# A change to a kernel

A Trainium2 kernel in raw Bass. Each change is traced through the code before it is run; then its result is given, and at the end why.

## The inputs

From the reference program:

~~~python
kernel_name = 'mk_xattn_seq_d1_seqx_r4_ef9d15'
~~~

The reference program's inputs, by name, type and shape:

~~~text
x: float32 [4, 512, 512]
ctx_2048: float32 [4, 64, 512]
L0_xattn_ln1_scale: float32 [512]
L0_xattn_ln1_offset: float32 [512]
L0_xattn_wq1: float32 [512, 2048]
L0_xattn_bq1: float32 [2048]
L0_xattn_wk1: float32 [512, 2048]
L0_xattn_bk1: float32 [2048]
L0_xattn_wv1: float32 [512, 2048]
L0_xattn_bv1: float32 [2048]
L0_xattn_wo1: float32 [2048, 512]
L0_xattn_bo1: float32 [512]
L0_xattn_bias_k1: float32 [1, 1, 16, 128]
L0_xattn_bias_v1: float32 [1, 1, 16, 128]
L0_xattn_ln2_scale: float32 [512]
L0_xattn_ln2_offset: float32 [512]
L0_xattn_wq2: float32 [512, 2048]
L0_xattn_bq2: float32 [2048]
L0_xattn_wk2: float32 [512, 2048]
L0_xattn_bk2: float32 [2048]
L0_xattn_wv2: float32 [512, 2048]
L0_xattn_bv2: float32 [2048]
L0_xattn_wo2: float32 [2048, 512]
L0_xattn_bo2: float32 [512]
L0_xattn_bias_k2: float32 [1, 1, 16, 128]
L0_xattn_bias_v2: float32 [1, 1, 16, 128]
L0_xattn_ln_mlp_scale: float32 [512]
L0_xattn_ln_mlp_offset: float32 [512]
L0_xattn_w_fc1: float32 [512, 2048]
L0_xattn_b_fc1: float32 [2048]
L0_xattn_w_fc2: float32 [2048, 512]
L0_xattn_b_fc2: float32 [512]
~~~

## The kernel

This version passes the check below. Parts that the changes do not touch are left out, as marked.

~~~python
import concourse.bass as bass
from concourse import mybir
from contextlib import ExitStack
F32 = mybir.dt.float32
F16 = mybir.dt.float16
U32 = mybir.dt.uint32
ALU = mybir.AluOpType
ACT = mybir.ActivationFunctionType
AX = mybir.AxisListType
RMAX = bass.bass_isa.ReduceOp.max
P = 128
B, Q, S, D, H, K, F = 4, 512, 64, 512, 16, 128, 2048
LAYERS = 2
C = D // P
TPB = Q // P
T = B * TPB
HS = H * S
BS = B * S
J = H // 2
G = 2
GH = H // G
FC = F // P
BLK = 512
EPS = 1e-5
QK_SCALE = float(K) ** -0.5
TOP = 2.0 ** 14
XTOP = 2.0 ** 11
LN_MAX = 23.0
EXP_MASK = 0x7F800000
WPARTS = 4
WB = FC // WPARTS
MLP_AHEAD = 3
W1_AT, W1_OUT = 8, 6
W2_AT, W2_OUT = 2, 0
VW_BANKS = 6
V_BQ, V_BK, V_BV, V_BIASK, V_BIASV, V_LNS = 0, H, 2 * H, 3 * H, 4 * H, 5 * H
# ... lines 37 to 43 left out
def program(nc, x_d, ctx_d, w_d, vec_d, rows_d, w12_d, y_d):
    with ExitStack() as ctx:
        def sb(name, shape, dt=F32):
            return ctx.enter_context(nc.sbuf_tensor(name, shape, dt))
        def sem(name):
            return ctx.enter_context(nc.semaphore(name))
# ... lines 50 to 57 left out
        hT = sb("hT", [P, 2, 2 * C, P], F16)
        xh = sb("xh", [P, D])
        xs = sb("xs", [P, 2, D], F16)
        crow = sb("crow", [P, D])
        vec = sb("vec", [P, V_ALL])
        kvb = sb("kvb", [P, LAYERS, 2, H])
        bq = sb("bq", [P, H])
        ones = sb("ones", [P, 1])
        neg_half = sb("neg_half", [P, 1])
        stats = sb("stats", [P, 6])
# ... lines 68 to 73 stand in the diff
        tot = sb("tot", [P, 2, H])
        mx = sb("mx", [P, 2, H])
        mw = sb("mw", [P, FC])
        lm = sb("lm", [P, 24])
        gm = sb("gm", [P, 24])
        msc = sb("msc", [P, G, C])
        up = sb("up", [P, 8])
# ... lines 81 to 85 left out
        UP_M, UP_VW, UP_H, UP_W1, UP_W2, UP_G = 0, 2, 3, 4, 5, 6
        def gm_layer(l):
            return 8 + 8 * l
        m16 = mreg[:].rearrange("p h n -> p (h n)").bitcast(F16).rearrange(
            "p (h b c a s) -> p h b c a s", h=H, b=B, c=C, a=2)
        mblk = mreg[:].rearrange("p h (u n) -> p (h u) n", u=2)
        mblk16 = mreg[:].rearrange("p h n -> p (h n)").bitcast(F16).rearrange("p (k a n) -> p k a n", a=2, n=BLK)
        v16 = vreg[:].rearrange("p b j n -> p (b j n)").bitcast(F16).rearrange(
            "p (b j a n) -> p b j a n", b=B, j=J, a=2)
        vblk = vreg[:].rearrange("p b j n -> p (b j) n")
        vblk16 = vreg[:].rearrange("p b j n -> p (b j n)").bitcast(F16).rearrange("p (k a n) -> p k a n", a=2, n=BLK)
        cT = ls[:, 0].rearrange("p (c s) -> p c s", c=C)
        look = ls[:, 1].rearrange("p (s n) -> p s n", s=2)
        ctemp = ph[:].rearrange("p a n -> p (a n)").bitcast(F32).rearrange("p (s n) -> p s n", s=2)
        orow = qk_bias[:, 0, GH * S:]
        qk_flat = qk_bias[:].rearrange("p b n -> p (b n)")
# ... lines 102 to 107 stand in the diff
            return mreg[:, h, 0:BLK]
        def wqv_at(h):
# ... lines 110 to 114 left out
        def mlp_rows_at(b):
            flat = vblk16[:, 0:4] if b == 0 else mblk16[:, W2_AT + FC + 4 * (b - 1):W2_AT + FC + 4 * b]
            return flat.rearrange("p k a n -> p (k a n)").rearrange("p (q e t) -> p q e t", q=TPB, e=2 * C)
        pairs = [ctx.enter_context(nc.psum_tensor(f"pair{s}", [P, 2 * BLK], F32)) for s in range(2)]
        kvp = [ctx.enter_context(nc.psum_tensor(f"kvp{s}", [P, BLK], F32)) for s in range(2)]
        acc = [ctx.enter_context(nc.psum_tensor(f"acc{s}", [P, BLK], F32)) for s in range(2)]
# ... lines 121 to 124 left out
        s_row = sem("s_row")
        s_mrow = sem("s_mrow")
        s_x = [sem(f"s_x{b}") for b in range(B)]
        s_wk = [sem(f"s_wk{j}") for j in range(J)]
        s_wq = [sem(f"s_wq{j}") for j in range(J)]
        s_wv = [sem(f"s_wv{j}") for j in range(J)]
        s_wo = [sem(f"s_wo{j}") for j in range(J)]
        s_w1 = [sem(f"s_w1_{k}") for k in range(WPARTS)]
        s_w2 = [sem(f"s_w2_{k}") for k in range(WPARTS)]
        s_look = [sem(f"s_look{k}") for k in range(2)]
        s_hT = [sem(f"s_hT{k}") for k in range(2)]
        s_hm = [sem(f"s_hm{b}") for b in range(B)]
# ... lines 137 to 148 left out
        s_lookmag = sem("s_lookmag")
# ... lines 150 to 154 left out
        s_mhi = sem("s_mhi")
        s_mlo = sem("s_mlo")
# ... lines 157 to 159 left out
        s_crow = sem("s_crow")
# ... lines 161 to 164 left out
        s_bn = sem("s_bn")
        s_mv = sem("s_mv")
# ... lines 167 to 174 stand in the diff
        s_ls = sem("s_ls")
        s_top = sem("s_top")
# ... lines 177 to 185 left out
        s_plo = sem("s_plo")
        s_pv = sem("s_pv")
        s_xc = sem("s_xc")
        s_xr = sem("s_xr")
        s_mlpsc = sem("s_mlpsc")
        s_whi = sem("s_whi")
        s_wlo = sem("s_wlo")
# ... lines 193 to 197 left out
        s_fc2 = sem("s_fc2")
        s_y = sem("s_y")
# ... lines 200 to 217 stand in the diff
        def _(sp):
            x_v = x_d.rearrange("(i p) d -> p i d", p=P)
# ... lines 220 to 222 left out
            def load_wk(l, j):
                sp.dma_start(mreg[:, 2 * j:2 * j + 2, 0:BLK], w_src(l, WK, j)).then_inc(s_wk[j], 16)
# ... lines 225 to 231 stand in the diff
            def load_x(b):
# ... lines 233 to 248 stand in the diff
                    sp.wait_ge(s_pv, n - 1)
                sp.dma_start_transpose(pt_hi[:, n % 2], ph[:, 0]).then_inc(s_pthi[n % 2], 16)
            def turn_lo(n):
                sp.wait_ge(s_plo, n + 1)
                if n >= 1:
                    sp.wait_ge(s_pv, n)
                sp.dma_start_transpose(pt_lo[:], ph[:, 1]).then_inc(s_ptlo, 16)
# ... lines 256 to 264 left out
            load_wq(0, J - 1)
            sp.wait_ge(s_acc0, 1)
            sp.dma_start(crow[0:1, :], rows_d[R_BO:R_BO + 1, :]).then_inc(s_row, 16)
            load_x(0)
            for j in range(J):
# ... lines 270 to 287 stand in the diff
                        turn_rows(base + i + 2)
                    if last:
                        if i == 6:
# ... lines 291 to 311 stand in the diff
                            sp.wait_ge(s_ls, 2 * (base + 2 * TPB))
                            load_orow(l + 1)
                        if i >= 8:
                            load_wk(l + 1, i - 8)
                        if i >= 9:
                            sp.wait_ge(s_pv, base + 2 * TPB)
                            load_wq(l + 1, i - 9)
                if not last:
# ... lines 320 to 323 left out
                    sp.dma_start(crow[0:1, :], rows_d[R_BO + l + 1:R_BO + l + 2, :]).then_inc(s_row, 16)
                    sp.wait_ge(s_pv, base + T)
                    for j in range(J):
                        load_wo(l + 1, j)
# ... lines 328 to 342 stand in the diff
                    sp.dma_start(y_v[:, i, :], x[:, i, :]).then_inc(s_out, 16)
            sp.wait_ge(s_out, 16 * T)
        @block.gpsimd
        def _(pool):
# ... lines 347 to 349 left out
            def all_max(count, at, cols):
                pool.wait_ge(s_lm, count)
                g.partition_all_reduce(gm[:, at:at + cols], lm[:, at:at + cols], P, RMAX).then_inc(s_gm, 1)
            def rstd_of(n):
                pool.wait_ge(s_mv, n + 1)
                g.tensor_scalar(ve[:], mv[:, 1:2], EPS, XTOP ** -2, ALU.add, ALU.mult).then_inc(s_ve, 1)
                pool.wait_ge(s_ve, n + 1)
                pool.wait_ge(s_const, 1)
                g.tensor_tensor(rstd[:], ve[:], neg_half[:], ALU.pow).then_inc(s_rstd, 1)
# ... lines 359 to 377 stand in the diff
                g.tensor_tensor(v, v, tot[:, n % 2, :].unsqueeze(2).to_broadcast([P, H, S]), ALU.mult).then_inc(s_prob, 1)
            def crow_part(l, h):
                pool.wait_ge(s_wo[h // 2], 16 * (l + 1))
                o = l * V_LAYER + V_BIASV + h
                g.tensor_scalar(ctemp[:, h % 2], wo_at(h), vec[:, o:o + 1], 1.0, ALU.mult, ALU.mult).then_inc(s_ctemp, 1)
                pool.wait_ge(s_ctemp, H * l + h + 1)
                if h:
                    pool.wait_ge(s_csum, H * l + h)
# ... lines 386 to 397 stand in the diff
                    pool.wait_ge(s_xc, base)
                g.memset(crow[:], 0.0).then_inc(s_acc0, 1)
# ... lines 400 to 402 left out
                all_max(3 + 3 * l, gm_layer(l) + 2, 2)
                if l:
# ... lines 405 to 419 stand in the diff
                normalise(base)
                rows_lo(base + 3)
                rstd_of(base + 4)
                normalise(base + 1)
# ... lines 424 to 477 stand in the diff
            def kv_evict(l, phase, j):
                u = pair_no(l, phase, j)
                act.wait_ge(s_kvmm, u + 1)
                for hh in range(2):
                    h = 2 * j + hh
                    dst = v_at(h) if phase else k_at(h)
                    last = a.activation(dst, kvp[j % 2][:, hh * BS:(hh + 1) * BS], ACT.Identity,
                                        bias=kvb[:, l, phase, h:h + 1])
                last.then_inc(s_kv, 1)
            def m_head(l, h):
                n = H * l + h
                act.wait_ge(s_qkbmm, n + 1)
                if h == GH:
                    act.wait_ge(s_bq, H * (l + 1))
                a.activation(qk_bias[:, :, h * S:(h + 1) * S], acc[h % 2][:, 0:BS].rearrange("p (b s) -> p b s", b=B),
                             ACT.Copy, scale=QK_SCALE).then_inc(s_qkb, 1)
                act.wait_ge(s_mmm, n + 1)
                act.wait_ge(s_msc, G * l + h // GH + 1)
                for c in range(C):
# ... lines 497 to 518 stand in the diff
                    act.wait_ge(s_vwmm, k + 1 if b == 0 else B * (J * l + j + 1))
                    a.activation(v16[:, b, j, 0], vw_bank[(B * j + b) % VW_BANKS], ACT.Copy,
                                 scale=up[:, UP_VW:UP_VW + 1]).then_inc(s_vhi, 1)
# ... lines 522 to 527 left out
            def probs_hi(n):
                act.wait_ge(s_prob, n + 1)
                if n:
                    act.wait_ge(s_pthi[(n - 1) % 2], 16 * ((n - 1) // 2 + 1))
                a.activation(ph[:, 0], ls[:, n % 2], ACT.Copy, scale=TOP).then_inc(s_phi, 1)
            for l in range(LAYERS):
# ... lines 534 to 536 left out
                for j in range(J):
# ... lines 538 to 570 stand in the diff
                for i in range(2, T):
                    probs_hi(base + i - 1)
                    exps(base + i)
# ... lines 574 to 598 stand in the diff
            chained = [0]
            mags = [0]
            def link(instruction):
                chained[0] += 1
                instruction.then_inc(s_dve, 1)
                dve.wait_ge(s_dve, chained[0])
# ... lines 605 to 631 left out
            def m_scale(l, grp):
                at = gm_layer(l) + 2 * grp
                dve.wait_ge(s_gm, 2 + 3 * l + grp)
                link(v.tensor_scalar(bound[:, 0:1], gm[:, at:at + 1], gm[:, at + 1:at + 2], bound[:, 1 + l:2 + l],
                                     ALU.mult, ALU.mult))
                power(bound[:, 0:1], UP_M + grp)
                o = l * V_LAYER + V_LNS
                v.tensor_scalar(msc[:, grp], vec[:, o:o + C], up[:, UP_M + grp:UP_M + grp + 1], None,
                                ALU.mult).then_inc(s_msc, 1)
                dve.wait_ge(s_msc, G * l + grp + 1)
                link(v.tensor_scalar(dn_l[:, grp:grp + 1], dn[:, UP_M + grp:UP_M + grp + 1], QK_SCALE / XTOP, None,
# ... lines 643 to 655 stand in the diff
                                apply_absolute_value=True).then_inc(s_lookmag, 1)
            def row_stats(n):
                if n < T:
                    dve.wait_ge(s_x[n // TPB], 16)
                else:
                    dve.wait_ge(s_xr, n - T + 1)
                v.bn_stats(stats[:], x[:, n % T, :]).then_inc(s_bn, 1)
                dve.wait_ge(s_bn, n + 1)
                v.bn_aggr(mv[:], stats[:]).then_inc(s_mv, 1)
            def norm_rows(n):
                dve.wait_ge(s_rstd, n + 1)
                if n:
# ... lines 668 to 673 stand in the diff
                    dve.wait_ge(s_vhi, k + 1)
                    v.scalar_tensor_tensor(v16[:, b, j, 1], vw_bank[(B * j + b) % VW_BANKS], up[:, UP_VW:UP_VW + 1],
                                           v16[:, b, j, 0], ALU.mult, ALU.subtract).then_inc(s_vlo, 1)
            def tile_top(n):
                slot = n % 2
                b = n % T // TPB
                for grp in range(G):
                    at = slice(grp * BLK, (grp + 1) * BLK)
# ... lines 682 to 704 left out
            def probs_lo(n):
                dve.wait_ge(s_phi, n + 1)
                if n:
                    dve.wait_ge(s_ptlo, 16 * n)
                v.scalar_tensor_tensor(ph[:, 1], ls[:, n % 2], TOP, ph[:, 0], ALU.mult,
                                       ALU.subtract).then_inc(s_plo, 1)
            def tile_out(n):
                dve.wait_ge(s_pv, n + 1)
                dve.wait_ge(s_xc, n + 1)
                v.scalar_tensor_tensor(x[:, n % T, :], acc[n % 2][:], dn_vw[:, 0:1], x[:, n % T, :],
                                       ALU.mult, ALU.add).then_inc(s_xr, 1)
            def w_lo(k):
                landed, src, dst, col = w_block(k)
                dve.wait_ge(s_whi, k + 1)
                v.scalar_tensor_tensor(dst[:, 1], src, up[:, col:col + 1], dst[:, 0], ALU.mult,
                                       ALU.subtract).then_inc(s_wlo, 1)
# ... lines 721 to 734 left out
            for l in range(LAYERS):
                base = T * l
                last_layer = l == LAYERS - 1
                for j in range(J):
# ... lines 739 to 745 left out
                    if l and j == 3:
# ... lines 747 to 774 stand in the diff
                dve.wait_ge(s_lookmag, FC * (l + 1))
                at = gm_layer(l) + 4
                v.tensor_reduce(lm[:, at:at + 1], mx[:, 0, 0:J], AX.X, ALU.max)
                v.tensor_reduce(lm[:, at + 1:at + 2], mx[:, 1], AX.X, ALU.max)
# ... lines 779 to 794 stand in the diff
                row_stats(base + 4)
                vw_lo(l, 3)
                tile_sums(base + 1)
# ... lines 798 to 803 stand in the diff
                        norm_rows(base + i + 2)
# ... lines 805 to 828 stand in the diff
                        power(gm[:, gm_layer(l) + 6:gm_layer(l) + 7], col)
                        if last_layer:
                            link(v.tensor_tensor(dn_f[:, 1:2], dn[:, UP_W2:UP_W2 + 1], dn[:, UP_G:UP_G + 1], ALU.mult))
                        else:
                            at = gm_layer(l) + 6
                            link(v.tensor_scalar(bound[:, 4:5], gm[:, at:at + 1], bound[:, 3:4], float(D),
                                                 ALU.mult, ALU.mult))
# ... lines 836 to 868 stand in the diff
        def _(pe):
# ... lines 870 to 882 left out
            def m_head(l, h):
# ... lines 884 to 888 left out
                elif l:
# ... lines 890 to 901 stand in the diff
            def vw_pair(l, j):
                pe.wait_ge(s_wo[j], 16 * (l + 1))
                pe.wait_ge(s_kv, pair_no(l, 1, j) + 1)
                for b in range(B):
# ... lines 906 to 914 left out
                    for par in range(2):
                        last = t_.matmul(vw_bank[k % VW_BANKS][par * S:(par + 1) * S, :],
                                         v_at(2 * j + par)[:, b * S:(b + 1) * S], wo_at(2 * j + par),
                                         start=True, stop=True)
                    last.then_inc(s_vwmm, 1)
            def logits(n):
                l, i = divmod(n, T)
                b = i // TPB
# ... lines 923 to 929 stand in the diff
                    pe.wait_ge(s_ls, 2 * (n - 1))
                for grp in range(G):
                    for c in range(C):
                        for half, mhalf in ((0, 0), (0, 1), (1, 0)):
                            last = t_.matmul(pairs[slot][:, grp * BLK:(grp + 1) * BLK], hT[:, slot, half * C + c, :],
# ... lines 935 to 937 left out
            def attend(n):
# ... lines 939 to 947 left out
                for half, vhalves in ((0, (0, 1)), (1, (0,))):
                    if half:
                        pe.wait_ge(s_ptlo, 16 * (n + 1))
                    for j in range(J):
                        for vhalf in vhalves:
                            last = t_.matmul(acc[slot][:], pt_lo[:, j, :] if half else pt_hi[:, slot, j, :],
                                             v16[:, b, j, vhalf], start=(j == 0 and half + vhalf == 0),
                                             stop=(j == J - 1 and half == 1))
                last.then_inc(s_pv, 1)
            def fc1(b, f):
# ... lines 958 to 964 stand in the diff
                for c in range(C):
                    for whalf, half in ((0, 0), (0, 1), (1, 0)):
                        last = t_.matmul(kvp[f % 2][:], w[:, whalf, c * P:(c + 1) * P], rows[:, :, half * C + c, :],
                                         start=(c == 0 and whalf + half == 0), stop=(c == C - 1 and whalf == 1))
                last.then_inc(s_fc1, 1)
# ... lines 970 to 978 stand in the diff
                        pe.wait_ge(s_y, TPB * (b - 1) + q + 1)
                    for half, whalf in ((0, 0), (0, 1), (1, 0)):
                        last = t_.matmul(pairs[q // 2][:, (q % 2) * BLK:(q % 2 + 1) * BLK],
                                         gh[:, f % 2, half, q * P:(q + 1) * P], w[:, whalf],
                                         start=(f == 0 and half + whalf == 0), stop=(f == FC - 1 and half == 1))
                    if f == FC - 1 and q < TPB - 1:
                        last.then_inc(s_fc2t, 1)
                last.then_inc(s_fc2, 1)
            pe.wait_ge(s_const, 1)
            for l in range(LAYERS):
# ... lines 989 to 1003 left out
                pe.wait_ge(s_vlo, B * J * l + 27)
                t_.matmul(acc[0][:], ones[:, 0:1].to_broadcast([P, P]), crow[:], start=True, stop=True).then_inc(s_crowmm, 1)
                for i in range(2, T):
                    logits(base + i)
                    attend(base + i - 2)
# ... lines 1009 to 1025 stand in the diff
    from concourse.bass_utils import run_bass_kernel_spmd
    w = {k.replace("L0_xattn_", ""): np.asarray(v) for k, v in inputs.items()}
# ... lines 1028 to 1056 left out
~~~

## The check

Each version is built for the chip and then run in the instruction-level simulator with its race detector on. The run must end, and the outputs must be finite and agree with the reference within bounds. A version can fail by a data race, a semaphore race, a deadlock, NaN or inf, wrong values, a read of memory that it has not written, or a refusal by the build. The simulator fills memory that was never written with NaN and refuses most reads of bytes that still belong to an earlier tile.

## Change 1, to the kernel above

~~~diff
--- before.py
+++ after.py
@@ -68,6 +68,10 @@
         mv = sb("mv", [P, 2])
         ve = sb("ve", [P, 1])
         rstd = sb("rstd", [P, 1])
+        stats_m = sb("stats_m", [P, 6])
+        mv_m = sb("mv_m", [P, 2])
+        ve_m = sb("ve_m", [P, 1])
+        rstd_m = sb("rstd_m", [P, 1])
         top = sb("top", [P, 2, H])
         ntop = sb("ntop", [P, 2, H])
         etop = sb("etop", [P, 2, H])
@@ -102,6 +106,10 @@
         g32 = qk_flat[:, 0:2 * Q].rearrange("p (s n) -> p s n", s=2)
         gh = qk_flat[:, 2 * Q:4 * Q].bitcast(F16).rearrange("p (s a n) -> p s a n", s=2, a=2)
         srow_m, orow_m = vblk[:, 4], vblk[:, 5]
+        def xh_m(m):
+            return vblk[:, 6] if m < TPB else xh[:]
+        def xs_m(m):
+            return vblk16[:, 7] if m < TPB else xs[:]
         def k_at(h):
             return mreg[:, h, BLK:BLK + BS]
         def wk_at(h):
@@ -167,8 +175,16 @@
         s_ve = sem("s_ve")
         s_rstd = sem("s_rstd")
         s_xh = sem("s_xh")
-        s_xm = sem("s_xm")
-        s_xa = sem("s_xa")
+        s_mbn = sem("s_mbn")
+        s_mmv = sem("s_mmv")
+        s_mve = sem("s_mve")
+        s_mrstd = sem("s_mrstd")
+        s_mxh = sem("s_mxh")
+        s_mxm = sem("s_mxm")
+        s_mxa = sem("s_mxa")
+        s_mxhi = sem("s_mxhi")
+        s_mxlo = sem("s_mxlo")
+        s_mxc = sem("s_mxc")
         s_xhi = sem("s_xhi")
         s_xlo = sem("s_xlo")
         s_L = sem("s_L")
@@ -200,18 +216,21 @@
         block = ctx.enter_context(nc.Block())
         def pair_no(l, phase, j):
             return 2 * J * l + J * phase + j
-        MLP0 = T * LAYERS
+        ATT = T * LAYERS
         def turned(eng, n):
-            if n < MLP0:
-                eng.wait_ge(s_hT[n % 2], 16 * (n // 2 + 1))
-            else:
-                b, q = divmod(n - MLP0, TPB)
-                eng.wait_ge(s_hm[b], 16 * (q + 1))
+            eng.wait_ge(s_hT[n % 2], 16 * (n // 2 + 1))
+        def turned_m(eng, m):
+            eng.wait_ge(s_hm[m // TPB], 16 * (m % TPB + 1))
+        def w1_no(f):
+            return f if f < MLP_AHEAD else 2 * f - MLP_AHEAD + 1
+        def w2_no(f):
+            return MLP_AHEAD + 2 * f if f <= FC - MLP_AHEAD else FC + f
+        w_order = sorted([(w1_no(f), 0, f) for f in range(FC)] + [(w2_no(f), 1, f) for f in range(FC)])
         def w_block(k):
-            f = k // 2
-            if k % 2 == 0:
-                return s_w1[f // WB], vblk[:, W1_AT + f], vblk16[:, W1_OUT + f], UP_W1
-            return s_w2[f // WB], mblk[:, W2_AT + f], mblk16[:, W2_OUT + f], UP_W2
+            _, second, f = w_order[k]
+            if second:
+                return s_w2[f // WB], mblk[:, W2_AT + f], mblk16[:, W2_OUT + f], UP_W2
+            return s_w1[f // WB], vblk[:, W1_AT + f], vblk16[:, W1_OUT + f], UP_W1
         def late_blocks(f):
             return range(2 * (f + MLP_AHEAD), min(2 * (f + MLP_AHEAD + 1), 2 * FC))
         @block.sync
@@ -225,7 +244,7 @@
             def load_wq(l, j):
                 sp.dma_start(vreg[:, 0:2, j, :], w_src(l, WQ, j)).then_inc(s_wq[j], 16)
             def load_wv(l, j):
-                sp.wait_ge(s_mlo, H * l + 2 * j + 2)
+                sp.wait_ge(s_mlo, 2 * (H * l + 2 * j + 2))
                 sp.dma_start(vreg[:, 0:2, j, :], w_src(l, WV, j)).then_inc(s_wv[j], 16)
             def load_wo(l, j):
                 sp.dma_start(vreg[:, 2:4, j, :], w_src(l, WO, j)).then_inc(s_wo[j], 16)
@@ -233,16 +252,20 @@
                 sp.dma_start(x[:, b * TPB:(b + 1) * TPB, :], x_v[:, b * TPB:(b + 1) * TPB, :]).then_inc(s_x[b], 16)
             def load_orow(l):
                 sp.dma_start(orow, rows_d[R_LNO + l:R_LNO + l + 1, :].to_broadcast([P, D])).then_inc(s_orow, 16)
+            def load_look(l, n):
+                if FC * l + n >= 2:
+                    sp.wait_ge(s_lookmag, FC * l + n - 1)
+                at = (l * FC + n) * BLK
+                sp.dma_start(look[:, n % 2], w12_d[:, at:at + BLK]).then_inc(s_look[n % 2], 16)
             def turn_rows(n):
                 sp.wait_ge(s_xlo, n + 1)
-                src = xs[:].rearrange("p a d -> p (a d)")
-                if n < MLP0:
-                    if n >= 2:
-                        sp.wait_ge(s_L, 2 * (n - 1))
-                    sp.dma_start_transpose(hT[:, n % 2], src).then_inc(s_hT[n % 2], 16)
-                else:
-                    b, q = divmod(n - MLP0, TPB)
-                    sp.dma_start_transpose(mlp_rows_at(b)[:, q], src).then_inc(s_hm[b], 16)
+                if n >= 2:
+                    sp.wait_ge(s_L, 2 * (n - 1))
+                sp.dma_start_transpose(hT[:, n % 2], xs[:].rearrange("p a d -> p (a d)")).then_inc(s_hT[n % 2], 16)
+            def turn_mlp(m):
+                sp.wait_ge(s_mxlo, m + 1)
+                b, q = divmod(m, TPB)
+                sp.dma_start_transpose(mlp_rows_at(b)[:, q], xs_m(m).rearrange("p a d -> p (a d)")).then_inc(s_hm[b], 16)
             def turn_hi(n):
                 sp.wait_ge(s_phi, n + 1)
                 if n >= 2:
@@ -270,18 +293,26 @@
                 load_wo(0, j)
             for l in range(LAYERS):
                 base = T * l
+                load_look(l, 0)
+                load_look(l, 1)
                 for j in range(J):
                     load_wv(l, j)
-                if l == 0:
-                    for b in range(1, B):
-                        load_x(b)
+                    load_look(l, j + 2)
+                for n in range(J + 2, FC):
+                    load_look(l, n)
                 turn_rows(base)
                 turn_rows(base + 1)
+                if l == 0:
+                    load_x(1)
                 turn_rows(base + 2)
+                if l == 0:
+                    load_x(2)
                 last = l == LAYERS - 1
                 for i in range(1, T):
                     turn_hi(base + i - 1)
                     turn_lo(base + i - 1)
+                    if l == 0 and i == 1:
+                        load_x(3)
                     if not last and i == T - 1:
                         sp.dma_start(cT, ctx_d.rearrange("p (c s) -> p c s", c=C)).then_inc(s_ctx, 16)
                     if i + 2 < T:
@@ -291,21 +322,17 @@
                             sp.wait_ge(s_pv, base + TPB)
                             sp.dma_start(srow_m, rows_d[R_MLP_S:R_MLP_S + 1, :].to_broadcast([P, D])).then_inc(s_mrow, 16)
                             sp.dma_start(orow_m, rows_d[R_MLP_O:R_MLP_O + 1, :].to_broadcast([P, D])).then_inc(s_mrow, 16)
+                        if i >= 8 and i % 2 == 0:
+                            turn_mlp((i - 8) // 2)
                         for n in range(WPARTS):
-                            if i == 10 + n:
+                            if i == 10 + n + n // 2:
                                 sp.wait_ge(s_pv, base + 2 * TPB + TPB * (n // 2))
                                 at = W1_AT + n * WB
                                 sp.dma_start(vblk[:, at:at + WB, :].rearrange("p k n -> p (k n)"),
                                              w12_d[:, n * WB * BLK:(n + 1) * WB * BLK]).then_inc(s_w1[n], 16)
-                        if i == 13:
-                            turn_rows(MLP0)
-                        if i == 14:
-                            turn_rows(MLP0 + 1)
-                            turn_rows(MLP0 + 2)
-                            sp.wait_ge(s_xc, MLP0)
+                        if i == 15:
+                            sp.wait_ge(s_xc, ATT)
                             sp.dma_start(crow[:], rows_d[R_BFC2:R_BFC2 + 1, :].to_broadcast([P, D])).then_inc(s_row, 16)
-                        if i == 15:
-                            turn_rows(MLP0 + 3)
                     else:
                         if i == 8:
                             sp.wait_ge(s_L, 2 * (base + 2 * TPB))
@@ -328,15 +355,16 @@
                 else:
                     sp.wait_ge(s_L, 2 * (base + T))
                     for n in range(WPARTS):
+                        if n == 1:
+                            turn_hi(base + T - 1)
+                            turn_lo(base + T - 1)
                         at = W2_AT + n * WB
                         src = w12_d[:, FC * BLK + n * WB * BLK:FC * BLK + (n + 1) * WB * BLK]
                         sp.dma_start(mblk[:, at:at + WB, :].rearrange("p k n -> p (k n)"), src).then_inc(s_w2[n], 16)
-                    turn_hi(base + T - 1)
-                    turn_lo(base + T - 1)
             for b in range(B):
                 if b + 1 < B:
                     for q in range(TPB):
-                        turn_rows(MLP0 + TPB * (b + 1) + q)
+                        turn_mlp(TPB * (b + 1) + q)
                 for q in range(TPB):
                     i = TPB * b + q
                     sp.wait_ge(s_y, i + 1)
@@ -359,19 +387,28 @@
             def rows_lo(n):
                 pool.wait_ge(s_xhi, n + 1)
                 g.tensor_tensor(xs[:, 1], xh[:], xs[:, 0], ALU.subtract).then_inc(s_xlo, 1)
-            def mlp_affine(n):
-                pool.wait_ge(s_xh, n + 1)
+            def rstd_mlp(m):
+                pool.wait_ge(s_mmv, m + 1)
+                g.tensor_scalar(ve_m[:], mv_m[:, 1:2], EPS, XTOP ** -2, ALU.add, ALU.mult).then_inc(s_mve, 1)
+                pool.wait_ge(s_mve, m + 1)
+                g.tensor_tensor(rstd_m[:], ve_m[:], neg_half[:], ALU.pow).then_inc(s_mrstd, 1)
+            def affine_mlp(m):
+                pool.wait_ge(s_mxh, m + 1)
                 pool.wait_ge(s_mlpsc, 1)
-                g.tensor_tensor(xh[:], xh[:], srow_m, ALU.mult).then_inc(s_xm, 1)
-                pool.wait_ge(s_xm, n - MLP0 + 1)
-                g.tensor_tensor(xh[:], xh[:], orow_m, ALU.add).then_inc(s_xa, 1)
+                g.tensor_tensor(xh_m(m), xh_m(m), srow_m, ALU.mult).then_inc(s_mxm, 1)
+                pool.wait_ge(s_mxm, m + 1)
+                g.tensor_tensor(xh_m(m), xh_m(m), orow_m, ALU.add).then_inc(s_mxa, 1)
+            def lo_mlp(m):
+                pool.wait_ge(s_mxhi, m + 1)
+                g.tensor_tensor(xs_m(m)[:, 1], xh_m(m), xs_m(m)[:, 0], ALU.subtract).then_inc(s_mxlo, 1)
             def add_crow(n):
                 pool.wait_ge(s_xh, n + 1)
-                if n < MLP0:
-                    pool.wait_ge(s_crow, n // T + 1)
-                else:
-                    pool.wait_ge(s_row, 16 * (LAYERS + 1))
+                pool.wait_ge(s_crow, n // T + 1)
                 g.tensor_tensor(x[:, n % T, :], x[:, n % T, :], crow[:], ALU.add).then_inc(s_xc, 1)
+            def add_crow_mlp(m):
+                pool.wait_ge(s_mxh, m + 1)
+                pool.wait_ge(s_row, 16 * (LAYERS + 1))
+                g.tensor_tensor(x[:, m, :], x[:, m, :], crow[:], ALU.add).then_inc(s_mxc, 1)
             def normalise(n):
                 pool.wait_ge(s_rc, n + 1)
                 v = ls[:, n % 2].rearrange("p (h s) -> p h s", h=H)
@@ -386,12 +423,6 @@
                 else:
                     pool.wait_ge(s_row, 16 * (l + 1))
                 g.tensor_tensor(crow[:], crow[:], ctemp[:, h % 2], ALU.add).then_inc(s_csum, 1)
-            def w_hi(k):
-                landed, src, dst, col = w_block(k)
-                pool.wait_ge(landed, 16)
-                if k >= 4:
-                    pool.wait_ge(s_wlo, k - 3)
-                g.tensor_scalar(dst[:, 0], src, up[:, col:col + 1], 1.0, ALU.mult, ALU.mult).then_inc(s_whi, 1)
             for l in range(LAYERS):
                 base = T * l
                 if l:
@@ -405,15 +436,13 @@
                     pool.wait_ge(s_ptlo, 16 * base)
                 else:
                     pool.wait_ge(s_vec, 16)
-                for h in range(GH):
+                for h in range(H):
                     crow_part(l, h)
                 rstd_of(base)
                 rows_lo(base)
                 rstd_of(base + 1)
                 rows_lo(base + 1)
                 rstd_of(base + 2)
-                for h in range(GH, H):
-                    crow_part(l, h)
                 all_max(4 + 3 * l, gm_layer(l) + 4, 3)
                 rows_lo(base + 2)
                 rstd_of(base + 3)
@@ -424,54 +453,42 @@
                 for i in range(4):
                     add_crow(base + i)
                 for i in range(2, T):
+                    late = l == LAYERS - 1 and i >= 6
+                    q = (i - 6) // 2
                     if i + 2 < T:
                         add_crow(base + i + 2)
                     if i + 3 < T:
                         rstd_of(base + i + 3)
                     if i + 2 < T:
                         rows_lo(base + i + 2)
-                    if l == LAYERS - 1:
-                        if i == 13:
-                            rstd_of(MLP0)
-                            mlp_affine(MLP0)
-                            rows_lo(MLP0)
-                            rstd_of(MLP0 + 1)
-                        if i == 14:
-                            mlp_affine(MLP0 + 1)
-                            rows_lo(MLP0 + 1)
-                            rstd_of(MLP0 + 2)
-                            mlp_affine(MLP0 + 2)
-                            rows_lo(MLP0 + 2)
-                            rstd_of(MLP0 + 3)
-                        if i == 15:
-                            mlp_affine(MLP0 + 3)
-                            w_hi(0)
-                            rows_lo(MLP0 + 3)
+                    if late and i % 2 == 0 and q > 0:
+                        lo_mlp(q - 1)
                     normalise(base + i)
-            for k in range(1, 2 * MLP_AHEAD):
-                w_hi(k)
-            for q in range(TPB):
-                add_crow(MLP0 + q)
+                    if late and q < TPB:
+                        if i % 2 == 0:
+                            rstd_mlp(q)
+                        else:
+                            affine_mlp(q)
             for b in range(B):
                 for f in range(FC):
                     n = FC * b + f
-                    row = MLP0 + TPB * (b + 1) + f // 4
-                    if b + 1 < B and f % 4 == 0:
-                        rstd_of(row)
+                    m = TPB * (b + 1) + f // 3
+                    more = b + 1 < B and f < 12
+                    if more and f % 3 == 0:
+                        rstd_mlp(m)
+                    if more and f % 3 == 2:
+                        lo_mlp(m)
                     pool.wait_ge(s_gelu, n + 1)
                     if n >= 2:
                         pool.wait_ge(s_fc2, n - 1)
                     g.tensor_scalar(gh[:, f % 2, 0], g32[:, f % 2], up[:, UP_G:UP_G + 1], 1.0,
                                     ALU.mult, ALU.mult).then_inc(s_ghi, 1)
-                    if b == 0:
-                        for k in late_blocks(f):
-                            w_hi(k)
-                    if b + 1 < B and f % 4 == 1:
-                        mlp_affine(row)
-                    if b + 1 < B and f % 4 == 2:
-                        rows_lo(row)
-                    if b + 1 < B and f % 4 == 3:
-                        add_crow(row)
+                    if more and f % 3 == 1:
+                        affine_mlp(m)
+                    if b == 0 and 8 <= f < 12:
+                        add_crow_mlp(f - 8)
+                    if b + 1 < B and f >= 12:
+                        add_crow_mlp(TPB * (b + 1) + f - 12)
         @block.scalar
         def _(act):
             a = nc.scalar
@@ -497,22 +514,30 @@
                     last = a.activation(m16[:, h, :, c, 0, :],
                                         pairs[h % 2][:, c * BS:(c + 1) * BS].rearrange("p (b s) -> p b s", b=B),
                                         ACT.Copy, scale=msc[:, h // GH, c:c + 1])
-                last.then_inc(s_mhi, 1)
-            def look_at(l, n):
-                if l:
-                    act.wait_ge(s_plo, T * l)
-                if FC * l + n >= 2:
-                    act.wait_ge(s_lookmag, FC * l + n - 1)
-                at = (l * FC + n) * BLK
-                act.dma_start(look[:, n % 2], w12_d[:, at:at + BLK]).then_inc(s_look[n % 2], 16)
+                    if c % 2:
+                        last.then_inc(s_mhi, 1)
             def rows_hi(n):
-                if n < MLP0:
-                    act.wait_ge(s_xh, n + 1)
-                else:
-                    act.wait_ge(s_xa, n - MLP0 + 1)
+                act.wait_ge(s_xh, n + 1)
                 if n:
                     turned(act, n - 1)
                 a.activation(xs[:, 0], xh[:], ACT.Copy).then_inc(s_xhi, 1)
+            def hi_mlp(m):
+                act.wait_ge(s_mxa, m + 1)
+                if m == TPB:
+                    turned(act, ATT - 1)
+                if m:
+                    turned_m(act, m - 1)
+                a.activation(xs_m(m)[:, 0], xh_m(m), ACT.Copy).then_inc(s_mxhi, 1)
+            def w_hi(k):
+                landed, src, dst, col = w_block(k)
+                act.wait_ge(landed, 16)
+                if k == 0:
+                    act.wait_ge(s_mxlo, TPB)
+                    turned_m(act, TPB - 1)
+                _, second, f = w_order[k]
+                if f >= 2:
+                    act.wait_ge(s_wlo, (w2_no if second else w1_no)(f - 2) + 1)
+                a.activation(dst[:, 0], src, ACT.Copy, scale=up[:, col:col + 1]).then_inc(s_whi, 1)
             def vw_hi(l, j):
                 for b in range(B):
                     k = B * (J * l + j) + b
@@ -538,33 +563,24 @@
                     kv_evict(l, 0, j)
                 for h in range(H):
                     m_head(l, h)
-                    if h == 1:
-                        look_at(l, 0)
-                        look_at(l, 1)
-                    if h == 5:
-                        look_at(l, 2)
-                    if h == 9:
-                        look_at(l, 3)
                 for j in range(J):
                     kv_evict(l, 1, j)
-                    if j < 6:
-                        look_at(l, 4 + 2 * j)
-                        look_at(l, 5 + 2 * j)
-                    if j == 2:
+                    if j == 3:
                         rows_hi(base)
-                    if j == 4:
+                    if j == 5:
                         rows_hi(base + 1)
+                rows_hi(base + 2)
                 exps(base)
-                rows_hi(base + 2)
                 act.wait_ge(s_vwsc, l + 1)
                 act.wait_ge(s_csum, H * (l + 1))
                 vw_hi(l, 0)
                 vw_hi(l, 1)
+                probs_hi(base)
+                vw_hi(l, 2)
                 exps(base + 1)
-                vw_hi(l, 2)
-                probs_hi(base)
+                vw_hi(l, 3)
                 rows_hi(base + 3)
-                for j in range(3, J):
+                for j in range(4, J):
                     vw_hi(l, j)
                 act.wait_ge(s_crowmm, l + 1)
                 a.activation(crow[:], acc[0][:], ACT.Copy).then_inc(s_crow, 1)
@@ -574,25 +590,28 @@
                     if i + 2 < T:
                         rows_hi(base + i + 2)
                     if l == LAYERS - 1:
-                        if i == 13:
-                            rows_hi(MLP0)
-                        if i == 14:
-                            rows_hi(MLP0 + 1)
-                            rows_hi(MLP0 + 2)
+                        if i >= 8 and i % 2 == 0:
+                            hi_mlp((i - 8) // 2)
                         if i == 15:
-                            rows_hi(MLP0 + 3)
+                            for k in range(MLP_AHEAD):
+                                w_hi(k)
                 probs_hi(base + T - 1)
+            for k in range(MLP_AHEAD, 2 * MLP_AHEAD):
+                w_hi(k)
             for b in range(B):
                 for f in range(FC):
                     n = FC * b + f
-                    if b + 1 < B and f % 4 == 2:
-                        rows_hi(MLP0 + TPB * (b + 1) + f // 4)
+                    if b + 1 < B and f < 12 and f % 3 == 2:
+                        hi_mlp(TPB * (b + 1) + f // 3)
                     act.wait_ge(s_fc1, n + 1)
                     if n >= 2:
                         act.wait_ge(s_g, n - 1)
                     o = V_BFC1 + f
                     a.activation(g32[:, f % 2], kvp[f % 2][:], ACT.Gelu, scale=dn_f[:, 0:1],
                                  bias=vec[:, o:o + 1]).then_inc(s_gelu, 1)
+                    if b == 0:
+                        for k in late_blocks(f):
+                            w_hi(k)
         @block.vector
         def _(dve):
             v = nc.vector
@@ -643,13 +662,14 @@
                                      ALU.mult))
             def m_lo(l, h):
                 n = H * l + h
-                dve.wait_ge(s_mhi, n + 1)
                 for c in range(C):
+                    dve.wait_ge(s_mhi, 2 * n + c // 2 + 1)
                     last = v.scalar_tensor_tensor(m16[:, h, :, c, 1, :],
                                                   pairs[h % 2][:, c * BS:(c + 1) * BS].rearrange("p (b s) -> p b s", b=B),
                                                   msc[:, h // GH, c:c + 1], m16[:, h, :, c, 0, :],
                                                   ALU.mult, ALU.subtract)
-                last.then_inc(s_mlo, 1)
+                    if c % 2:
+                        last.then_inc(s_mlo, 1)
             def look_mag(l, n):
                 dve.wait_ge(s_look[n % 2], 16 * (FC // 2 * l + n // 2 + 1))
                 v.tensor_reduce(mw[:, n:n + 1], look[:, n % 2], AX.X, ALU.max,
@@ -668,6 +688,19 @@
                     dve.wait_ge(s_xlo, n)
                 v.tensor_scalar(xh[:], x[:, n % T, :], mv[:, 0:1], rstd[:, 0:1], ALU.subtract,
                                 ALU.mult).then_inc(s_xh, 1)
+            def stats_mlp(m):
+                dve.wait_ge(s_xr, T * (LAYERS - 1) + m + 1)
+                v.bn_stats(stats_m[:], x[:, m, :]).then_inc(s_mbn, 1)
+                dve.wait_ge(s_mbn, m + 1)
+                v.bn_aggr(mv_m[:], stats_m[:]).then_inc(s_mmv, 1)
+            def norm_mlp(m):
+                dve.wait_ge(s_mrstd, m + 1)
+                if m == TPB:
+                    dve.wait_ge(s_xlo, ATT)
+                if m:
+                    dve.wait_ge(s_mxlo, m)
+                v.tensor_scalar(xh_m(m), x[:, m, :], mv_m[:, 0:1], rstd_m[:, 0:1], ALU.subtract,
+                                ALU.mult).then_inc(s_mxh, 1)
             def vw_lo(l, j):
                 for b in range(B):
                     k = B * (J * l + j) + b
@@ -747,28 +780,29 @@
                         tile_out(base - 1)
                     if j == J // 2 - 1:
                         m_max(l, 0)
-                    if j == J // 2:
+                    if j == J - 2:
                         m_scale(l, 0)
                 m_max(l, 1)
-                m_scale(l, 1)
                 for h in range(H):
+                    if h == GH - 2:
+                        m_scale(l, 1)
                     m_lo(l, h)
-                    if h % 4 == 3:
-                        look_mag(l, h // 4)
+                    if h % 2:
+                        look_mag(l, h // 2)
                 for j in range(J):
-                    if j == 0:
+                    if j == 1:
                         row_stats(base)
-                    if j == 2:
+                    if j == 3:
                         norm_rows(base)
                         row_stats(base + 1)
-                    if j == 4:
+                    if j == 5:
                         norm_rows(base + 1)
                         row_stats(base + 2)
                     dve.wait_ge(s_wo[j], 16 * (l + 1))
                     magnitude(mx[:, 1, 2 * j:2 * j + 2], vreg[:, 2:4, j, :])
-                    if j < 6:
-                        look_mag(l, 4 + 2 * j)
-                        look_mag(l, 5 + 2 * j)
+                    if j < J // 2:
+                        look_mag(l, J + 2 * j)
+                        look_mag(l, J + 2 * j + 1)
                     dve.wait_ge(s_kv, pair_no(l, 1, j) + 1)
                     magnitude(mx[:, 0, j:j + 1], vreg[:, 1, j, :])
                 dve.wait_ge(s_mag, mags[0])
@@ -779,16 +813,16 @@
                 v.tensor_reduce(lm[:, at + 2:at + 3], mw[:], AX.X, ALU.max).then_inc(s_lm, 1)
                 norm_rows(base + 2)
                 row_stats(base + 3)
+                tile_top(base)
                 dve.wait_ge(s_gm, 4 + 3 * l)
                 link(v.tensor_scalar(bound[:, 0:1], gm[:, at:at + 1], gm[:, at + 1:at + 2], float(K), ALU.mult, ALU.mult))
                 power(bound[:, 0:1], UP_VW)
                 v.tensor_scalar(dn_vw[:], dn[:, UP_VW:UP_VW + 1], 1.0 / TOP, None, ALU.mult).then_inc(s_vwsc, 1)
                 dve.wait_ge(s_vwsc, l + 1)
-                tile_top(base)
                 vw_lo(l, 0)
                 tile_sums(base)
+                vw_lo(l, 1)
                 tile_top(base + 1)
-                vw_lo(l, 1)
                 vw_lo(l, 2)
                 probs_lo(base)
                 norm_rows(base + 3)
@@ -798,6 +832,8 @@
                 for j in range(4, J):
                     vw_lo(l, j)
                 for i in range(2, T):
+                    late = last_layer and i >= 6
+                    q = (i - 6) // 2
                     tile_top(base + i)
                     probs_lo(base + i - 1)
                     if i + 2 < T:
@@ -805,24 +841,16 @@
                     if i + 3 < T:
                         row_stats(base + i + 3)
                     tile_out(base + i - 2)
-                    if last_layer:
-                        if i == 12:
-                            dve.wait_ge(s_mrow, 32)
-                            link(v.tensor_scalar(srow_m, srow_m, up[:, UP_H:UP_H + 1], 1.0 / XTOP, ALU.mult, ALU.mult))
-                            v.tensor_scalar(orow_m, orow_m, up[:, UP_H:UP_H + 1], None,
-                                            ALU.mult).then_inc(s_mlpsc, 1)
-                        if i == 13:
-                            row_stats(MLP0)
-                            norm_rows(MLP0)
-                            row_stats(MLP0 + 1)
-                        if i == 14:
-                            norm_rows(MLP0 + 1)
-                            row_stats(MLP0 + 2)
-                            norm_rows(MLP0 + 2)
-                            row_stats(MLP0 + 3)
-                        if i == 15:
-                            norm_rows(MLP0 + 3)
-                            w_lo(0)
+                    if last_layer and i == 7:
+                        dve.wait_ge(s_mrow, 32)
+                        link(v.tensor_scalar(srow_m, srow_m, up[:, UP_H:UP_H + 1], 1.0 / XTOP, ALU.mult, ALU.mult))
+                        v.tensor_scalar(orow_m, orow_m, up[:, UP_H:UP_H + 1], None,
+                                        ALU.mult).then_inc(s_mlpsc, 1)
+                    if late and q < TPB:
+                        if i % 2 == 0:
+                            stats_mlp(q)
+                        else:
+                            norm_mlp(q)
                     tile_sums(base + i)
                     if i == 3:
                         col = UP_W2 if last_layer else UP_W1
@@ -836,33 +864,36 @@
                             link(v.tensor_tensor(bound[:, 4:5], bound[:, 4:5], gm[:, 4:5], ALU.add))
                             power(bound[:, 4:5], UP_G)
                             link(v.tensor_tensor(dn_f[:, 0:1], dn[:, UP_W1:UP_W1 + 1], dn[:, UP_H:UP_H + 1], ALU.mult))
-            probs_lo(MLP0 - 1)
+            w_lo(0)
             w_lo(1)
-            tile_out(MLP0 - 2)
-            for k in range(2, 2 * MLP_AHEAD):
+            w_lo(2)
+            probs_lo(ATT - 1)
+            tile_out(ATT - 2)
+            for k in range(MLP_AHEAD, 2 * MLP_AHEAD):
                 w_lo(k)
-            tile_out(MLP0 - 1)
+            tile_out(ATT - 1)
             for b in range(B):
                 for f in range(FC):
                     n = FC * b + f
-                    row = MLP0 + TPB * (b + 1) + f // 4
-                    if b + 1 < B and f % 4 == 0:
-                        row_stats(row)
+                    m = TPB * (b + 1) + f // 3
+                    more = b + 1 < B and f < 12
+                    if more and f % 3 == 0:
+                        stats_mlp(m)
                     dve.wait_ge(s_ghi, n + 1)
                     v.scalar_tensor_tensor(gh[:, f % 2, 1], g32[:, f % 2], up[:, UP_G:UP_G + 1], gh[:, f % 2, 0],
                                            ALU.mult, ALU.subtract).then_inc(s_g, 1)
                     if b == 0:
                         for k in late_blocks(f):
                             w_lo(k)
-                    if b + 1 < B and f % 4 == 0:
-                        norm_rows(row)
+                    if more and f % 3 == 0:
+                        norm_mlp(m)
                 for q in range(TPB):
                     i = TPB * b + q
                     if q < TPB - 1:
                         dve.wait_ge(s_fc2t, (TPB - 1) * b + q + 1)
                     else:
                         dve.wait_ge(s_fc2, FC * (b + 1))
-                    dve.wait_ge(s_xc, MLP0 + i + 1)
+                    dve.wait_ge(s_mxc, i + 1)
                     v.scalar_tensor_tensor(x[:, i, :], pairs[q // 2][:, (q % 2) * BLK:(q % 2 + 1) * BLK], dn_f[:, 1:2],
                                            x[:, i, :], ALU.mult, ALU.add).then_inc(s_y, 1)
         @block.tensor
@@ -890,12 +921,12 @@
                     pe.wait_ge(s_xr, T * l)
                 t_.matmul(acc[h % 2][:, 0:BS], bq[:, h:h + 1].to_broadcast([P, P]), k_at(h),
                           start=True, stop=True).then_inc(s_qkbmm, 1)
-                if h >= 2:
-                    pe.wait_ge(s_mlo, n - 1)
-                elif l:
+                pe.wait_ge(s_wq[h // 2], 16 * (l + 1))
+                if h < 2 and l:
                     pe.wait_ge(s_ls, 2 * T * l)
-                pe.wait_ge(s_wq[h // 2], 16 * (l + 1))
                 for c in range(C):
+                    if h >= 2:
+                        pe.wait_ge(s_mlo, 2 * (n - 2) + c // 2 + 1)
                     last = t_.matmul(pairs[h % 2][:, c * BS:(c + 1) * BS], wqv_at(h)[:, c * P:(c + 1) * P], k_at(h),
                                      start=True, stop=True)
                 last.then_inc(s_mmm, 1)
@@ -923,7 +954,7 @@
                 slot = n % 2
                 pe.wait_ge(s_hT[slot], 16 * (n // 2 + 1))
                 if i == 0:
-                    pe.wait_ge(s_mlo, H * (l + 1))
+                    pe.wait_ge(s_mlo, 2 * H * (l + 1))
                 elif i == 2:
                     pe.wait_ge(s_vlo, B * J * l + 30)
                 if i >= 2:
@@ -958,7 +989,7 @@
                 n = FC * b + f
                 if n >= 2:
                     pe.wait_ge(s_gelu, n - 1)
-                pe.wait_ge(s_wlo, 2 * f + 1)
+                pe.wait_ge(s_wlo, w1_no(f) + 1)
                 pe.wait_ge(s_hm[b], 16 * TPB)
                 rows = mlp_rows_at(b)
                 w = vblk16[:, W1_OUT + f]
@@ -970,9 +1001,9 @@
             def fc2(b, f):
                 n = FC * b + f
                 pe.wait_ge(s_g, n + 1)
-                pe.wait_ge(s_wlo, 2 * f + 2)
+                pe.wait_ge(s_wlo, w2_no(f) + 1)
                 if n == 0:
-                    pe.wait_ge(s_ls, 2 * MLP0)
+                    pe.wait_ge(s_ls, 2 * ATT)
                 w = mblk16[:, W2_OUT + f]
                 for q in range(TPB):
                     if f == 0 and b:
@@ -1009,17 +1040,12 @@
                 attend(base + T - 2)
             fc1(0, 0)
             fc1(0, 1)
-            attend(MLP0 - 1)
+            attend(ATT - 1)
             fc2(0, 0)
-            for b in range(B):
-                if b:
-                    fc1(b, 0)
-                    fc1(b, 1)
-                    fc2(b, 0)
-                for f in range(1, FC):
-                    if f + 1 < FC:
-                        fc1(b, f + 1)
-                    fc2(b, f)
+            for n in range(1, B * FC):
+                if n + 1 < B * FC:
+                    fc1((n + 1) // FC, (n + 1) % FC)
+                fc2(n // FC, n % FC)
 def kernel(**inputs):
     import numpy as np
     import concourse.bacc as bacc
~~~

### Trace

1. Hunks in order.
- New `stats_m`, `mv_m`, `ve_m`, `rstd_m`. `xh_m`/`xs_m` use `vblk` 6 and `vblk16` 7 for m<4, then `xh`/`xs`.
- Ten `s_m*` semaphores replace `s_xm`, `s_xa`. New `w1_no`, `w2_no`, `w_order`.
- SP: `load_look` moves here from ACT, later `load_x`, `turn_mlp`, shifted w1 loads, w2 part 0 before the last turns.
- Pool: MLP helpers, all `crow_part` first, `w_hi` gone.
- ACT: `s_mhi` twice per head, `hi_mlp`, `w_hi`, changed vw/exps order.
- DVE: two `s_mlo` per head, moved `m_scale` and `tile_top`, `stats_mlp`/`norm_mlp`, moved `w_lo`.
- PE: rescaled `s_mlo` waits, new `s_wlo` waits, fc1 across batches.

2. Space: 6+2+1+1 floats, 40 bytes of data per partition. The declarations left out prevent a total. Semaphores grow by a net eight.

3. Half-head pipeline. `pairs[h%2]` is 1024 floats, two banks; BS=256, so c=0,1 sit in one bank and c=2,3 in the other. ACT increments `s_mhi` after c=1 and c=3. DVE waits `2 * n + c // 2 + 1`: head 0 needs 1 then 2, head 31 needs 63 then 64. Can DVE meet ACT in one bank? While DVE reads the first, ACT is in the second, which the Trainium skill's PSUM page allows. PE at n=2 waits 1 before c=0 and 2 before c=2, so DVE has left that bank, and ACT before it. Layer 1, h=2 is n=18 and waits 33, head 16's first half. `load_wv` and `logits` carry the factor two. Closed.

4. Look buffers lie in `ls[:, 1]`. The `s_plo` wait vanished with `look_at`; is layer 0's last reader ordered? SP passes `sp.wait_ge(s_pv, base + T)` before layer 1, and attention of tile 15 needs its transposed `ph[:, 1]`, hence its `probs_lo`. The first layer 1 exps into `ls[:, 1]` follow `tile_top(base+1)`, behind every `look_mag` on DVE.

5. Look order. `load_look(j+2)` waits for j+1 magnitudes; `look_mag(j)` follows m_lo of head 2j+1, and `load_wv(j)` needs only that head. Loads 10 to 15: number 15 waits for 14 magnitudes, reached at DVE j=2. `turn_rows(base)` comes after that. Does a cycle close? ACT needs it at j=5 in `rows_hi(base+1)`, while DVE j=2 needs only ACT's kv pair 2. No cycle. A slot's next load waits for its previous magnitude, so `s_look` has one DMA in flight.

6. Pool now runs 16 `crow_part` before `rstd_of(base)`. They wait on `s_wo`, `s_row`, `s_csum` and their own `s_ctemp`, none behind `norm_rows(base)`. ACT still waits `s_csum` H*(l+1) before `probs_hi(base)` writes the bytes of `ctemp`.

7. Start of attention. DVE: top 0, VW scale, vw_lo 0, sums 0, vw_lo 1, top 1, vw_lo 2, probs_lo 0. ACT: exps 0, vw_hi 0, 1, probs_hi 0, vw_hi 2, exps 1, vw_hi 3. `probs_hi(base)` needs `normalise(base)`, which needs sums 0 after vw_lo 0: met. vw_hi 2 uses k=8..11 and six banks, so k=11 needs lo of k=5, in vw_lo 1: met. The waits 27 and 30 agree with indices 2 = `acc[0]` and 4,5 = `pairs[0]`; top 1 reads `pairs[1]`. The vw pair's bank waits are left out; nothing printed ties them to exps 1. x loads: tile 4 statistics need `load_x(1)`, sent after `turn_rows(1)`; tiles 8 and 12 need loads sent well before.

8. Early MLP rows in layer 1. DVE i=6: `tile_out(base+4)`, then `stats_mlp(0)` waits `s_xr` 17. Pool i=6: `rstd_mlp(0)` after `normalise`. DVE i=7: `tile_out(base+5)` needed `s_pv` 22, so batch 0's V blocks 0..7 are free when `norm_mlp(0)` writes block 6. The `s_mrow` loads are issued at SP i=6. `up[UP_H]` exists already: layer 0 reads `dn[UP_H]` at i=3. Pool i=7 normalises before `affine_mlp(0)`, and DVE does sums 7 without needing the affine. At i=8 ACT runs `hi_mlp(0)`, Pool `lo_mlp(0)`, SP `turn_mlp(0)`. `norm_mlp(1)` at i=9 waits `s_mxlo` 1. Row 3: norm and affine at 13; hi, lo and turn at 14, with hi behind `turned_m` of row 2, sent at SP i=12. `exps(14)` precedes hi 3 and does not need `normalise(14)`.

9. Statistics reuse: `stats_mlp(m+1)` is queued on DVE behind `norm_mlp(m)`, which waited for the rstd made from `ve_m`. Pool rewrites `rstd_m` only after the next `s_mmv`, behind that norm in DVE's strict FIFO. `bn_aggr` waits `s_mbn`, and the pow waits `s_mve`.

10. w1 loads. i = 10, 11, 13, 14; blocks 8..15 wait `s_pv` base+8, blocks 16..23 wait base+12. At SP i=13, attend 11 needs `turn_lo(11)`, issued at i=12. No hang.

11. Numbering: w1 takes 0,1,2,4,6,...,28; w2 takes 3,5,...,29,30,31. All 32 are distinct and equal the position in `w_order`. Output of f overlies the source of f-2. k=2 waits `s_wlo` 1; k=7 (w2 f=2) waits 4; k=31 waits 30. Can ACT at i=15 hang in `w_hi(2)`? DVE finishes top, sums and outs of i=15, then `w_lo(0)`, needing only `w_hi(0)`. That one waits `s_mxlo` 4 and `s_hm[0]` 64, both from i=14, so blocks 6 and 7 are no longer in use. `probs_hi(15)` follows, then DVE's `probs_lo`. `w_hi(3)` waits for w2 part 0, which SP sends before `turn_hi(15)` and after `s_L` says M is consumed.

12. Streaming: fc1(f) with f>=4 needs k=2f-2, done in trip f-4; fc2(f) with f<=13 needs k=2f+3, done by trip f-2; fc2(14) needs 30 and fc2(15) needs 31, both done in trip 12. ACT's wait in trip f reaches back to about 2f+2, from DVE trip f-2. The copy reads SBUF and takes `up` as a per-partition scale, legal on ACT.

13. Later rows. m=4: `norm_mlp` waits `s_xlo` 32 and `s_mxlo` 4; `hi_mlp` waits the last hT turn. Row 7: norm at f=9, affine 10, hi and lo 11. fc1(1,0), placed before fc2(0,15), waits `s_hm[1]` 64, which depends on nothing after trip 11. SP turns 4..7 before waiting on `s_y`. fc1(1,1) waits gelu 16. fc2(1,0) waits `s_y`, whose fc2(0,15) is already ahead on PE. Each `s_hm` transpose waits for the previous one through `hi_mlp`.

14. Final residual: `add_crow_mlp` 0..3 at f=8..11, 4..7 at f=12..15, and likewise later, so `s_mxc` counts rows in order. Each follows `s_mxh` (the norm has read x) and `s_row` 48. The crow DMA waits `s_xc` 32, reached at Pool i=13.

15. No fault found. The riskiest access is `w_hi(0)` writing block 6 over the scratch rows, closed by `act.wait_ge(s_mxlo, TPB)`; its partner, block 7, is closed by `turned_m(act, TPB - 1)`. What remains is the left-out PE order around vw. The forecast is a pass.

Verdict before the run: it passes the check (chance of passing: 82 in 100).

### Result

The version passed the check. It also gave the right result on a Trainium2 chip.

## Why change 1 passed

A near version failed with a data race:

~~~text
PsumBankConflict: PSUM bank conflict (core 0): DVE READ(pair0) and the earlier Activation READ(pair0) both use PSUM bank 0, partitions 0-31, and nothing orders them: the earlier instruction is Activation instruction #19 and engine DVE is only synchronized with Activation instructions through #18.
Prior Instruction I-1596 : ACT Activation out=[dt.float16@mreg_set+128:[[32768, 128], [512, 4], [1, 64]]] in=[dt.float32@pair0_set+256:[[1024, 128], [1, 256]], 0, dt.float32@msc_set+1:[[8, 128], [1, 1]], 0] func=ActivationFunctionType.Copy  update:S[s_mhi]++1
[cut]
~~~

From that version to this one (the hunks that bear on the fault; 2 others are left out):

~~~diff
--- before.py
+++ after.py
@@ -245,5 +245,5 @@
                 sp.dma_start(vreg[:, 0:2, j, :], w_src(l, WQ, j)).then_inc(s_wq[j], 16)
             def load_wv(l, j):
-                sp.wait_ge(s_mlo, C * (H * l + 2 * j + 2))
+                sp.wait_ge(s_mlo, 2 * (H * l + 2 * j + 2))
                 sp.dma_start(vreg[:, 0:2, j, :], w_src(l, WV, j)).then_inc(s_wv[j], 16)
             def load_wo(l, j):
@@ -513,7 +512,9 @@
                 act.wait_ge(s_msc, G * l + h // GH + 1)
                 for c in range(C):
-                    a.activation(m16[:, h, :, c, 0, :],
-                                 pairs[h % 2][:, c * BS:(c + 1) * BS].rearrange("p (b s) -> p b s", b=B),
-                                 ACT.Copy, scale=msc[:, h // GH, c:c + 1]).then_inc(s_mhi, 1)
+                    last = a.activation(m16[:, h, :, c, 0, :],
+                                        pairs[h % 2][:, c * BS:(c + 1) * BS].rearrange("p (b s) -> p b s", b=B),
+                                        ACT.Copy, scale=msc[:, h // GH, c:c + 1])
+                    if c % 2:
+                        last.then_inc(s_mhi, 1)
             def rows_hi(n):
                 act.wait_ge(s_xh, n + 1)
@@ -662,9 +664,11 @@
                 n = H * l + h
                 for c in range(C):
-                    dve.wait_ge(s_mhi, C * n + c + 1)
-                    v.scalar_tensor_tensor(m16[:, h, :, c, 1, :],
-                                           pairs[h % 2][:, c * BS:(c + 1) * BS].rearrange("p (b s) -> p b s", b=B),
-                                           msc[:, h // GH, c:c + 1], m16[:, h, :, c, 0, :],
-                                           ALU.mult, ALU.subtract).then_inc(s_mlo, 1)
+                    dve.wait_ge(s_mhi, 2 * n + c // 2 + 1)
+                    last = v.scalar_tensor_tensor(m16[:, h, :, c, 1, :],
+                                                  pairs[h % 2][:, c * BS:(c + 1) * BS].rearrange("p (b s) -> p b s", b=B),
+                                                  msc[:, h // GH, c:c + 1], m16[:, h, :, c, 0, :],
+                                                  ALU.mult, ALU.subtract)
+                    if c % 2:
+                        last.then_inc(s_mlo, 1)
             def look_mag(l, n):
                 dve.wait_ge(s_look[n % 2], 16 * (FC // 2 * l + n // 2 + 1))
@@ -923,5 +927,5 @@
                 for c in range(C):
                     if h >= 2:
-                        pe.wait_ge(s_mlo, C * (n - 2) + c + 1)
+                        pe.wait_ge(s_mlo, 2 * (n - 2) + c // 2 + 1)
                     last = t_.matmul(pairs[h % 2][:, c * BS:(c + 1) * BS], wqv_at(h)[:, c * P:(c + 1) * P], k_at(h),
                                      start=True, stop=True)
@@ -951,5 +955,5 @@
                 pe.wait_ge(s_hT[slot], 16 * (n // 2 + 1))
                 if i == 0:
-                    pe.wait_ge(s_mlo, C * H * (l + 1))
+                    pe.wait_ge(s_mlo, 2 * H * (l + 1))
                 elif i == 2:
                     pe.wait_ge(s_vlo, B * J * l + 30)
~~~

The easiest place to break is the handover of `pairs[h % 2]` from ACT to DVE. The tile holds 1024 floats over two 512-float banks, and `BS` is 256. Slices `c` = 0 and 1 therefore share one bank, and 2 and 3 share the next. ACT increments `s_mhi` only under `if c % 2:`, and DVE waits for `2 * n + c // 2 + 1`. DVE enters a bank only after ACT's second read there.

The near version incremented after every `c`, and DVE waited for `C * n + c + 1`. DVE could then read `c` = 0 of head 0 while ACT read `c` = 1. The message shows exactly that: ACT reads `pair0_set+256` with `msc_set+1`, bank 0, and DVE is synchronized only through #18, not #19. Different columns do not help. The deciding rule is in the message and in the Trainium skill's PSUM page, which counts ScalarE and VectorE reads of one bank and quadrant as a collision.

`s_mlo` follows the same halves: PE's `2 * (n - 2) + c // 2 + 1`, `load_wv`'s doubled count and `2 * H * (l + 1)` agree with two increments per head. The kernel before the change signalled once per head, after all four slices. The near version on a chip: not run.

The trace in hindsight. The forecast was right. Step 3 decided it: it placed `c=0,1` in one bank, asked whether DVE can meet ACT there, and closed it with the increment after `c=1`. The recount of `s_mhi` 63 and 64 for the last head and of `s_mlo` 33 for n=18 agrees. So do the weight numbering in step 11 and the streaming counts in step 12.

Step 12 is inexact in a count: in trip 12 `w_hi(31)` waits `s_wlo` 30, which comes from DVE trip 11 (f-1, not f-2); that trip is still earlier, so nothing hangs. Step 7 rested on left-out lines: the contents of `vw_bank` are not printed, so "indices 2 = `acc[0]` and 4,5 = `pairs[0]`" is a guess, and it left the vw pair's bank waits open. The pass shows that the checker found no conflict there. Step 15 ranked `w_hi(0)` riskiest, while the near version broke at step 3's place.

To carry over. When a per-tile signal between ScalarE and VectorE is split into finer ones, check that each increment comes after the producer's last access to a whole PSUM bank, since reads of disjoint columns in one bank and quadrant still collide. Recount every wait on the split semaphores.
